# A change to a kernel

A Trainium2 kernel in raw Bass. Each change is traced through the code before it is run; then its result is given, and at the end why.

## The inputs

From the reference program:

~~~python
kernel_name = 'mk_sandwich_d1_jaxref_r8_a56e11'
_drawn_inputs = setup_inputs
def setup_inputs(seed: int=0):
    np.random.seed(seed)
    _w = jnp.asarray
    def _L0_attn_setup():
        import jax, jax.numpy as jnp
        import numpy as np
        DIM = 128
        BATCH = 4
        SEQ = 512
        key = jax.random.key(seed)
        ks = jax.random.split(key, 5)
        s = 1.0 / np.sqrt(DIM)
        x = jax.random.normal(ks[0], (BATCH, SEQ, DIM), dtype=jnp.float32)
        W_in = jax.random.uniform(ks[1], (DIM, DIM), jnp.float32, -s, s)
        b_in = jax.random.uniform(ks[2], (DIM,), jnp.float32, -s, s)
        W_out = jax.random.uniform(ks[3], (DIM, DIM), jnp.float32, -s, s)
        b_out = jax.random.uniform(ks[4], (DIM,), jnp.float32, -s, s)
        decay = jnp.float32(0.25)
        mix = jnp.float32(0.5)
        return {'x': x, 'W_in': W_in, 'b_in': b_in, 'W_out': W_out, 'b_out': b_out, 'decay': decay, 'mix': mix}
    _L0_attn_in = _L0_attn_setup()
    def _L0_ffn_setup():
        import jax, jax.numpy as jnp
        import numpy as np
        E = 8
        TOPK = 2
        D = 128
        F = 512
        B, S = (2, 64)
        def _gmm(x, W, expert_onehot):
            return jnp.einsum('te,td,edf->tf', expert_onehot, x, W)
        key = jax.random.key(seed)
        k1, k2, k3, k4, k5 = jax.random.split(key, 5)
        scale_d = 1.0 / np.sqrt(D)
        scale_f = 1.0 / np.sqrt(F)
        return {'inputs': jax.random.normal(k1, (B, S, D), jnp.float32), 'gate_kernel': jax.random.normal(k2, (D, E), jnp.float32) * scale_d, 'w0': jax.random.normal(k3, (E, D, F), jnp.float32) * scale_d, 'w1': jax.random.normal(k4, (E, D, F), jnp.float32) * scale_d, 'wo': jax.random.normal(k5, (E, F, D), jnp.float32) * scale_f}
    _L0_ffn_in = _L0_ffn_setup()
    _d = {'L0_attn_x': _L0_attn_in['x'], 'L0_attn_W_in': _L0_attn_in['W_in'], 'L0_attn_b_in': _L0_attn_in['b_in'], 'L0_attn_W_out': _L0_attn_in['W_out'], 'L0_attn_b_out': _L0_attn_in['b_out'], 'L0_attn_decay': _L0_attn_in['decay'], 'L0_attn_mix': _L0_attn_in['mix'], 'L0_ffn_gate_kernel': _L0_ffn_in['gate_kernel'], 'L0_ffn_w0': _L0_ffn_in['w0'], 'L0_ffn_w1': _L0_ffn_in['w1'], 'L0_ffn_wo': _L0_ffn_in['wo']}
    _x0 = _d['L0_attn_x']
    _d['L0_attn_x'] = jax.random.normal(jax.random.fold_in(jax.random.key(seed), 1), (8, 512, 128), dtype=_x0.dtype)
    del _x0
    return _d
def setup_inputs(seed=0):
    import zlib
    import numpy as np
    out = dict(_drawn_inputs(seed))
    spreads = {}
    factors = {}
    for name, (base, spread) in spreads.items():
        noise = np.random.default_rng([zlib.crc32(name.encode()), seed]).standard_normal(out[name].shape)
        drawn = base * np.exp(spread * noise) if base else spread * noise
        out[name] = jnp.asarray(drawn.astype(out[name].dtype))
    for name, factor in factors.items():
        out[name] = (out[name] * factor).astype(out[name].dtype)
    return out
~~~

## The kernel

This version passes the check below. Parts that the changes do not touch are left out, as marked.

~~~python
from contextlib import ExitStack
import concourse.bass as bass
from concourse import mybir
F32 = mybir.dt.float32
F32R = mybir.dt.float32r
BF16 = mybir.dt.bfloat16
I32 = mybir.dt.int32
U32 = mybir.dt.uint32
ALU = mybir.AluOpType
ACT = mybir.ActivationFunctionType
AX = mybir.AxisListType
P = 128
B, S, D = 8, 512, 128
E, F, K = 8, 512, 2
T = B * S
G = S // P
FC = F // P
EPS = 1e-5
REGION = T + P
ROW = D + 2
UNROLL = 8
UNROLL_PE = 16
TILES = T * K // P + E - 1
LEAD = -TILES % UNROLL
LEAD_PE = -TILES % UNROLL_PE
SPARE = TILES - T * K // P
NO_PAIR = 2 * K * T
WCOLS = E * F
W_CHUNKS = WCOLS // D
BIAS_ROWS = 96
Y_SLOTS = 4
def sandwich_kernel(nc, x_in, w_in_in, b_in_in, w_out_in, b_out_in, decay_in, mix_in,
                    gate_in, w0_in, w1_in, wo_in, out):
    ctx = ExitStack()
    with ctx:
        def sb(name, shape, dt=F32):
            return ctx.enter_context(nc.sbuf_tensor("sb_" + name, shape, dt))
        def sem(name):
            return ctx.enter_context(nc.semaphore(name))
        def pair(name, shape, dt=F32):
            return [sb(f"{name}{n}", shape, dt) for n in range(2)]
        expert_rows = nc.dram_tensor("expert_rows", [E * REGION + SPARE * P, ROW], F32)
        pair_rows = nc.dram_tensor("pair_rows", [T * K, D], F32)
        x = sb("x", [P, B * G, D])
        w_raw = sb("w_raw", [P, 3 * WCOLS])
# ... lines 46 to 66 left out
        eps = sb("eps", [P, 1])
# ... lines 68 to 71 left out
        token2_i = sb("token2_i", [P, B * G], I32)
# ... lines 73 to 97 left out
        weight = sb("weight", [P, K, B * G])
        denom = sb("denom", [P, B * G])
        weight0_square = sb("weight0_square", [P, B * G])
# ... lines 101 to 113 left out
        y_rows = [early[:, UNROLL * ROW + n * D:UNROLL * ROW + (n + 1) * D]
                  for n in range(Y_SLOTS)]
        x_hi, x_lo = pair("x_hi", [P, P], F32R), pair("x_lo", [P, P], F32R)
        gatedT = pair("gatedT", [P, F])
        silu = [w_raw[:, n * F:(n + 1) * F] for n in (0, 1)]
        gated = [w_raw[:, n * F:(n + 1) * F] for n in (2, 3)]
        y_pair = [sb(f"y_pair{n}", [P, 1], I32) for n in range(Y_SLOTS)]
        pairs_in = w_raw[:, WCOLS:WCOLS + B * G * K * D].rearrange(
            "p (b j k d) -> p b j k d", b=B, j=G, k=K)
        normed4 = [w_raw[:, n * G * D:(n + 1) * G * D].rearrange(
            "p (j d) -> p j d", j=G) for n in (4, 5)]
        scaled_var = pair("scaled_var", [P, G])
        inv4 = pair("inv4_", [P, G])
        stats4, mv4 = pair("stats4_", [P, G, 6]), pair("mv4_", [P, G, 2])
        sd4, rs4, nm4 = pair("sd4_", [P, G]), pair("rs4_", [P, G]), pair("nm4_", [P, G])
        bank = [ctx.enter_context(nc.psum_tensor(f"bank{n}", [P, 512], F32)) for n in range(8)]
        p_xn1T, p_hidden, p_xn2T, p_gate, p_rank = bank[:5]
        p_attn = bank[5:7]
        p_xeT, p_l1, p_l2, p_gatedT = bank[:4]
        p_y = bank[4:6]
        s_x = [sem("x_batch0_in"), sem("x_batch1_in"), sem("x_batch2_in"), sem("x_rest_in")]
        s_small, s_bias_in = sem("small_in"), sem("bias_in")
        s_w_in = [sem("w0_in"), sem("w1_in"), sem("wo_in")]
        s_w_hi = [sem("w0_hi"), sem("w1_hi")]
        s_w_lo = [sem("w0_lo"), sem("w1_lo")]
        s_pool_const, s_pool_step, s_const = sem("pool_const"), sem("pool_step"), sem("const")
        s_wT_ps, s_wT = sem("wT_ps"), sem("wT")
        s_apart = sem("waited_apart")
        names_a = ("stats1 mv1 sd1 rs1 xn1 xn1T_ps shifted mixed hidden_ps hidden states attn_ps "
                   "nm1 nm3 stats2 mv2 sd2 rs2 nm2 normed2 x1 stats3 mv3 sd3 rs3 xn2 "
                   "xn2T_ps xn2T gate_ps gap top8 choice choice_f onehot taken total "
                   "rank_ps rank place4 place")
        a = {n: sem("a_" + n) for n in names_a.split()}
        s_sent = [sem("rows_sent_even"), sem("rows_sent_odd")]
        s_count_ps, s_b, s_table, s_pads = sem("count_ps"), sem("b_step"), sem("table"), sem("pads")
        s_exp = sem("exp")
        names_c = "xeT_ps x_hi x_lo l1_ps l2_ps silu gated gatedT_ps gatedT y_ps y"
        c = {n: sem("c_" + n) for n in names_c.split()}
        s_rows_in = [sem(f"tile_in{n}") for n in range(UNROLL)]
        s_y_sent = [sem(f"y_sent{n}") for n in range(Y_SLOTS)]
        names_d = "weighed m stats mv scaled sd inv rs nm normed out"
        d = {n: sem("d_" + n) for n in names_d.split()}
        s_pairs_in = [sem("pairs_in_even"), sem("pairs_in_odd")]
        s_out = sem("out_written")
        def wait(eng, s, value):
            if not (isinstance(value, int) and value <= 0):
                eng.wait_ge(s, value)
        def wait_apart(eng, s, value):
            eng.wait_ge(s, value).then_inc(s_apart, 1)
        def in_range(n, count):
            return not isinstance(n, int) or 0 <= n < count
        def steps_of(*steps):
            for step, b, n in steps:
                if in_range(b, B):
                    step(b, n)
        def rounds_of_a(eng, a_round):
            for i in (-2, -1, 0, 1):
                a_round(i, i % 2)
            with eng.Fori(2, B - 3, 2) as i:
                for r in (0, 1):
                    a_round(i + r, r)
            for i in range(B - 2, B + 2):
                a_round(i, i % 2)
        def rounds_of_d(eng, a_round):
            for i in (0, 1, 2):
                a_round(i, i % 2)
            with eng.Fori(3, B - 2, 2) as i:
                for r in (0, 1):
                    a_round(i + r, 1 - r)
            for i in (B - 1, B):
                a_round(i, i % 2)
        def rounds_of_tiles(eng, a_round, unroll=UNROLL, lead=LEAD):
            for r in range(unroll - lead):
                a_round(0, r)
            with eng.Fori(unroll, TILES + lead - unroll + 1, unroll) as base:
                for r in range(-lead, unroll - lead):
                    a_round(base, r)
            for r in range(-lead, 3 - lead):
                a_round(TILES + lead, r)
        def chunks_of(n):
            return slice(n * W_CHUNKS, (n + 1) * W_CHUNKS)
        def subtract_hi(eng, n):
            return eng.tensor_tensor(w_parts[:, chunks_of(n), 1, :], w_raw_chunks[:, chunks_of(n)],
                                     w_parts[:, chunks_of(n), 0, :].bitcast(F32), ALU.subtract)
        def x_tile(b):
            return lambda j: x[:, bass.ds(b * G + j, 1), :].rearrange("p o d -> p (o d)")
        def y_of(b, k):
            return pairs_in[:, bass.ds(b, 1), :, k, :].rearrange("p o j d -> p (o j) d")
        def m_tile(b):
            return lambda j: pairs_in[:, bass.ds(b, 1), j, 0, :].rearrange("p o d -> p (o d)")
        def tiles_of(t, b):
            return t[:, bass.ds(b * G, G)]
        def pad_experts(eng, first_expert):
            eng.wait_ge(s_b, 2)
            for e in range(first_expert, E, 2):
                first = eng.value_load(pad_start_i[0:1, e:e + 1], min_val=e * REGION,
                                       max_val=e * REGION + T)
                eng.dma_start(expert_rows[bass.ds(first, P), :], pad_row[:]).then_inc(s_pads, 16)
        block = ctx.enter_context(nc.Block())
        @block.sync
        def _(sp):
            tokens = x_in.rearrange("b (j p) d -> p (b j) d", p=P)
            sp.dma_start(x[:, 0:G], tokens[:, 0:G]).then_inc(s_x[0], 16)
            sp.dma_start(gate[:], gate_in).then_inc(s_small, 16)
            sp.dma_start(b_rows[:], b_out_in.rearrange("(o n) -> o n", o=1).broadcast_to(
                [BIAS_ROWS, D])).then_inc(s_bias_in, 16)
            sp.dma_start(x[:, G:2 * G], tokens[:, G:2 * G]).then_inc(s_x[1], 16)
            sp.wait_ge(s_small, 16 * 6)
            sp.dma_start(x[:, 2 * G:3 * G], tokens[:, 2 * G:3 * G]).then_inc(s_x[2], 16)
            sp.dma_start(x[:, 3 * G:], tokens[:, 3 * G:]).then_inc(s_x[3], 16)
            for n, w in enumerate((w0_in, w1_in)):
                sp.dma_start(w_raw[:, n * WCOLS:(n + 1) * WCOLS].rearrange(
                    "p (e f) -> p e f", e=E), w.rearrange("e d f -> d e f")
                             ).then_inc(s_w_in[n], 16)
            sp.dma_start(w_raw[:, 2 * WCOLS:].rearrange("p (e c n) -> p e c n", e=E, c=FC),
                         wo_in.rearrange("e (c p) n -> p e c n", p=P)).then_inc(s_w_in[2], 16)
            pad_experts(sp, 0)
            sp.wait_ge(s_table, 1)
            def first_row(t):
                return sp.value_load(tile_row_i[0:1, bass.ds(t, 1)], min_val=0,
                                     max_val=E * REGION + (SPARE - 1) * P)
            def load_tile(first, r):
                sp.dma_start(taken_rows[r][:],
                             expert_rows[bass.ds(first, P), :]).then_inc(s_rows_in[r], 16)
            ahead = [first_row(r) for r in range(4)]
            sp.wait_ge(s_pads, 16 * E)
            sp.wait_ge(s_sent[0], 16 * K * G * (B // 2))
            sp.wait_ge(s_sent[1], 16 * K * G * (B // 2) + 16 * SPARE)
            for r in range(UNROLL):
                load_tile(ahead[r] if r < len(ahead) else first_row(r), r)
            for r in range(UNROLL - LEAD):
                sp.wait_ge(c["y"], r + 1)
                load_tile(first_row(UNROLL + r), r)
            with sp.Fori(2 * UNROLL, TILES + LEAD - UNROLL + 1, UNROLL) as base:
                for r in range(-LEAD, UNROLL - LEAD):
                    sp.wait_ge(c["y"], base + (r - UNROLL + 1))
                    load_tile(first_row(base + r), r % UNROLL)
            for n in range(Y_SLOTS):
                sp.wait_ge(s_y_sent[n], 16 * len(range(n, TILES, Y_SLOTS)))
            pairs = pair_rows[:].rearrange("(b j p k) d -> b p j k d", b=B, p=P, k=K)
            def load_pairs(b, par):
                sp.dma_start(pairs_in[:, bass.ds(b, 1)].rearrange("p o j k d -> p (o j k d)"),
                             pairs[bass.ds(b, 1)].rearrange("o p j k d -> (o p) j k d")
                             ).then_inc(s_pairs_in[par], 16)
            for b in (0, 1):
                load_pairs(b, b)
            with sp.Fori(2, B - 1, 2) as b:
                for r in (0, 1):
                    sp.wait_ge(s_pairs_in[r], 8 * b)
                    load_pairs(b + r, r)
            results = out.rearrange("b (j p) d -> b p j d", p=P)
            with sp.Fori(0, B) as b:
                sp.wait_ge(d["out"], b + 1)
                sp.dma_start(results[bass.ds(b, 1)].rearrange("o p j d -> (o p) j d"),
                             tiles_of(x, b)).then_inc(s_out, 16)
            sp.wait_ge(s_out, 16 * B)
        @block.gpsimd
        def _(pool):
            pool.memset(ident[:], 0.0)
            pool.memset(before_b[:], 1.0)
            pool.memset(ones_f[:], 1.0)
            pool.memset(ones_b[:], 1.0)
            pool.memset(pad_row[:], 0.0).then_inc(s_pool_step, 1)
            pool.wait_ge(s_pool_step, 1)
            pool.affine_select(out=ident[:], in_=ident[:], compare_op=ALU.not_equal, fill=1.0,
                               base=0, pattern=[[-1, P]], channel_multiplier=1)
            pool.affine_select(out=before_b[:], in_=before_b[:], compare_op=ALU.is_gt, fill=0.0,
                               base=0, pattern=[[1, P]], channel_multiplier=-1)
            pool.memset(pad_row[:, D:D + 1], float(NO_PAIR))
            pool.iota(expert_i[:], pattern=[[1, E]], base=0, channel_multiplier=0)
            pool.iota(token2_i[:], pattern=[[2 * P, B * G]], base=0, channel_multiplier=2)
            pool.iota(tile_i[:], pattern=[[1, TILES]], base=0,
                      channel_multiplier=0).then_inc(s_pool_const, 1)
            pool.wait_ge(s_pool_const, 1)
            for n in range(SPARE):
                first = E * REGION + n * P
                pool.dma_start(expert_rows[first:first + P, :], pad_row[:]).then_inc(s_sent[1], 16)
            pool.wait_ge(s_w_hi[0], 1)
            subtract_hi(pool, 0).then_inc(s_w_lo[0], 1)
            def a_round(i, par):
                b = i - 2
                if in_range(b, B):
                    wait_apart(pool, a["place"], b + 1)
                    for j in range(G):
                        for k in range(K):
                            pool.indirect_dma_start(
                                expert_rows[:, :],
                                bass.IndirectOffsetOnAxis(ap=place[par][:, k, j:j + 1], axis=0),
                                row[par][:, j, :], None).then_inc(s_sent[par], 16)
            rounds_of_a(pool, a_round)
            def c_round(base, r):
                t = base + (r - 3)
                if in_range(t, TILES):
                    slot = (r - 3) % Y_SLOTS
                    wait_apart(pool, c["y"], t + 1)
                    pool.indirect_dma_start(
                        pair_rows[:, :],
                        bass.IndirectOffsetOnAxis(ap=y_pair[slot][:, 0:1], axis=0),
                        y_rows[slot][:], None, bounds_check=T * K - 1,
                        oob_is_err=False).then_inc(s_y_sent[slot], 16)
            rounds_of_tiles(pool, c_round)
            pool.wait_ge(s_exp, 1)
            def weigh(b, par):
                pool.wait_ge(s_pairs_in[par], 8 * (b - par) + 16)
                rows = y_of(b, 1)
                pool.tensor_tensor(rows, rows, weight[:, 1, bass.ds(b * G, G), None].broadcast_to(
                    [P, G, D]), ALU.mult).then_inc(d["weighed"], 1)
            def add(b, par):
                pool.wait_ge(d["normed"], b + 1)
                pool.tensor_tensor(tiles_of(x, b), tiles_of(x, b), normed4[par],
                                   ALU.add).then_inc(d["out"], 1)
            for b in range(4):
                weigh(b, b % 2)
            with pool.Fori(0, B - 5, 2) as b:
                for r in (0, 1):
                    add(b + r, r)
                    weigh(b + (r + 4), r)
            for b in range(B - 4, B):
                add(b, b % 2)
        @block.scalar
        def _(act):
            for to, of in ((decay, decay_in), (mix, mix_in)):
                act.dma_start(to[:], of.rearrange("(o n) -> o n", o=1).broadcast_to(
                    [P, 1])).then_inc(s_small, 16)
            act.dma_start(w_in[:], w_in_in).then_inc(s_small, 16)
            act.dma_start(w_out[:], w_out_in).then_inc(s_small, 16)
            act.dma_start(b_in[:], b_in_in.rearrange("(p o) -> p o", o=1)).then_inc(s_small, 16)
            act.wait_ge(s_const, 1)
            def root(to, of, name_in, name_out):
                def step(b, n):
                    act.wait_ge(a[name_in], b + 1)
                    act.activation(to[n][:], of[n][:, :, 1], ACT.Sqrt,
                                   bias=eps[:]).then_inc(a[name_out], 1)
                return step
            def normalise(to, of, rs, nm, s_done):
                for j in range(G):
                    last = act.activation(to(j), of(j), ACT.Identity, scale=rs[:, j:j + 1],
                                          bias=nm[:, j:j + 1])
                last.then_inc(s_done, 1)
            root1, root2, root3 = (root(*of) for of in (
                (sd1, mv1, "mv1", "sd1"), (sd2, mv2, "mv2", "sd2"), (sd3, mv3, "mv3", "sd3")))
            def normalise1(b, n):
                act.wait_ge(a["nm1"], b + 1)
                normalise(lambda j: xn1[:, j, :], x_tile(b), rs1[n], nm1[n], a["xn1"])
            def shift(b, n):
                if isinstance(b, int) and b == 0:
                    act.wait_ge(s_const, 2)
                act.wait_ge(a["xn1T_ps"], b + 1)
                act.activation(shifted[:, 1:S], p_xn1T[:, 0:S - 1], ACT.Copy,
                               scale=one_minus_mix[:]).then_inc(a["shifted"], 1)
            def relu(b, n):
                act.wait_ge(a["hidden_ps"], b + 1)
                act.activation(hidden, p_hidden[:], ACT.Relu,
                               bias=b_in[:]).then_inc(a["hidden"], 1)
            def normalise2(b, n):
                act.wait_ge(a["nm2"], b + 1)
                normalise(lambda j: normed2[:, j, :], lambda j: p_attn[n][:, j * D:(j + 1) * D],
                          rs2[n], nm2[n], a["normed2"])
            def normalise3(b, n):
                if n:
                    wait(act, s_sent[1], 8 * K * G * (b - 1) + 16 * SPARE)
                else:
                    wait(act, s_sent[0], 8 * K * G * b)
                act.wait_ge(a["nm3"], b + 1)
                normalise(lambda j: row[n][:, j, 0:D], x_tile(b), rs3[n], nm3[n], a["xn2"])
            def turned(b, n):
                act.wait_ge(a["xn2T_ps"], b + 1)
                act.activation(xn2T[:], p_xn2T[:], ACT.Copy).then_inc(a["xn2T"], 1)
            def a_round(i, par):
                now, one, two, nxt = i, i - 1, i - 2, i + 1
                odd = 1 - par
                steps_of((turned, two, par), (root2, one, odd), (normalise2, one, odd),
                         (normalise1, nxt, odd), (relu, now, par), (root1, i + 2, par),
                         (root3, one, odd), (shift, nxt, odd), (normalise3, one, odd))
# ... lines 388 to 402 left out
                                   ACT.Silu).then_inc(c["silu"], 1)
                t = base + (r - 2)
                if in_range(t, TILES):
                    act.wait_ge(c["gatedT_ps"], t + 1)
                    act.activation(gatedT[r % 2][:], p_gatedT[:],
                                   ACT.Copy).then_inc(c["gatedT"], 1)
            rounds_of_tiles(act, c_round)
            act.wait_ge(a["gap"], B)
            act.activation(weight[:, 1, :], logit_gap[:], ACT.Exp).then_inc(s_exp, 1)
            def d_round(i, par):
                if in_range(i, B):
                    act.wait_ge(d["scaled"], i + 1)
                    act.activation(sd4[par][:], scaled_var[par][:], ACT.Sqrt,
                                   bias=eps[:]).then_inc(d["sd"], 1)
                b = i - 1
                if in_range(b, B):
                    wait(act, d["out"], b - 1)
                    act.wait_ge(d["nm"], b + 1)
                    normalise(lambda j: normed4[1 - par][:, j, :],
                              m_tile(b), rs4[1 - par], nm4[1 - par], d["normed"])
            rounds_of_d(act, d_round)
        @block.vector
        def _(dve):
            dve.memset(eps[:], EPS)
            dve.memset(shifted[:, 0:1], 0.0)
            dve.memset(b_parts[:], 0.0)
            dve.memset(taken[0][:, G, :], 0.0).then_inc(s_const, 1)
            def constants():
                dve.wait_ge(s_pool_const, 1)
                dve.tensor_copy(expert_f[:], expert_i[:])
# ... lines 433 to 436 left out
                dve.tensor_scalar(one_minus_mix[:], mix[:], -1.0, 1.0, ALU.mult,
                                  ALU.add).then_inc(s_const, 1)
                dve.tensor_scalar(decay_row[:].rearrange("p (j n) -> p j n", j=G),
                                  ones_f[:, None, :].broadcast_to([P, G, P]), decay[:], None,
# ... lines 441 to 444 left out
            def split_bias():
# ... lines 446 to 458 left out
                for n in range(3):
                    last = dve.tensor_copy(b_parts[32 * n:32 * n + 1, :],
                                           b_part[n][32 * n:32 * n + 1, :])
                last.then_inc(s_const, 1)
            def stats(to, rows, s_stats):
                for j in range(G):
                    last = dve.bn_stats(to[:, j, :], rows(j))
                last.then_inc(s_stats, 1)
            def mean_var(mv, of, b, s_stats, s_mv):
                wait_apart(dve, s_stats, b + 1)
                for j in range(G):
                    last = dve.bn_aggr(mv[:, j, :], of[:, j, :])
                last.then_inc(s_mv, 1)
            def minus_mean_over_sd(nm, mv, rs, b, s_rs, s_nm):
                dve.wait_ge(s_rs, b + 1)
                dve.scalar_tensor_tensor(out=nm[:], in0=mv[:, :, 0], scalar=-1.0, in1=rs[:],
                                         op0=ALU.mult, op1=ALU.mult).then_inc(s_nm, 1)
            norms = {1: (stats1, mv1, sd1, rs1, nm1), 2: (stats2, mv2, sd2, rs2, nm2),
                     3: (stats3, mv3, sd3, rs3, nm3)}
            def mv_step(k):
                def step(b, n):
                    mean_var(norms[k][1][n], norms[k][0][n], b, a[f"stats{k}"], a[f"mv{k}"])
                return step
            def rs_step(k):
                def step(b, n):
                    dve.wait_ge(a[f"sd{k}"], b + 1)
                    dve.reciprocal(norms[k][3][n][:], norms[k][2][n][:]).then_inc(a[f"rs{k}"], 1)
                return step
            def nm_step(k):
                def step(b, n):
                    minus_mean_over_sd(norms[k][4][n], norms[k][1][n], norms[k][3][n], b,
                                       a[f"rs{k}"], a[f"nm{k}"])
                return step
# ... lines 492 to 494 left out
            def sums1(b, n):
                if isinstance(b, int) and b < len(s_x):
                    dve.wait_ge(s_x[b], 16)
                stats(stats1[n], x_tile(b), a["stats1"])
            def sums2(b, n):
                wait_apart(dve, a["attn_ps"], b + 1)
                stats(stats2[n], lambda j: p_attn[n][:, j * D:(j + 1) * D], a["stats2"])
            def sums3(b, n):
                wait_apart(dve, a["x1"], b + 1)
                stats(stats3[n], x_tile(b), a["stats3"])
            def mix_rows(b, n):
                dve.wait_ge(a["shifted"], b + 1)
                dve.scalar_tensor_tensor(out=mixed, in0=p_xn1T[:], scalar=mix[:], in1=shifted,
                                         op0=ALU.mult, op1=ALU.add).then_inc(a["mixed"], 1)
            def scan(b, n):
                if isinstance(b, int) and b == 0:
                    split_bias()
                dve.wait_ge(a["hidden"], b + 1)
                dve.tensor_tensor_scan(states[:], decay_row[:], hidden, 0.0, ALU.mult,
                                       ALU.add).then_inc(a["states"], 1)
            def residual(b, n):
                dve.wait_ge(a["normed2"], b + 1)
                dve.tensor_tensor(tiles_of(x, b), tiles_of(x, b), normed2[:],
                                  ALU.add).then_inc(a["x1"], 1)
            logits = p_gate[:, 0:G * E].rearrange("p (j e) -> p j e", j=G)
            def top(b, n):
                wait_apart(dve, a["gate_ps"], b + 1)
                for j in range(G):
                    last = dve.max(top8[n][:, j, :], logits[:, j, :])
                last.then_inc(a["top8"], 1)
            def top_experts(b, n):
                wait_apart(dve, a["top8"], b + 1)
                for j in range(G):
                    last = dve.max_index(choice8[n][:, j, :], top8[n][:, j, :], logits[:, j, :])
                last.then_inc(a["choice"], 1)
                dve.tensor_tensor(logit_gap[:, bass.ds(b * G, G)], top8[n][:, :, 1],
                                  top8[n][:, :, 0], ALU.subtract).then_inc(a["gap"], 1)
            def choices(b, n):
                dve.wait_ge(a["choice"], b + 1)
                dve.tensor_copy(choice_f[n][:], choice8[n][:, :, 0:K].rearrange(
                    "p j k -> p k j")).then_inc(a["choice_f"], 1)
            def one_hot(b, n):
                dve.wait_ge(a["choice_f"], b + 1)
                dve.tensor_tensor(
                    onehot[n][:].rearrange("p k j e -> p (k j) e"),
                    expert_f[:, None, :].broadcast_to([P, K * G, E]),
                    choice_f[n][:].rearrange("p k j -> p (k j)")[:, :, None].broadcast_to(
                        [P, K * G, E]), ALU.is_equal).then_inc(a["onehot"], 1)
                dve.tensor_copy(row[n][:, :, D + 1], choice_f[n][:, 0, :])
                dve.tensor_copy(row[n][:, :, D], token2_f[:, bass.ds(b * G, G)])
            def taken_by(b, n):
                dve.wait_ge(a["onehot"], b + 1)
                dve.tensor_tensor(taken[n][:, 0:G, :], onehot[n][:, 0], onehot[n][:, 1],
                                  ALU.add).then_inc(a["taken"], 1)
            def taken_so_far(b, n):
                dve.wait_ge(a["taken"], b + 1)
                with nc.allow_low_precision("whole numbers up to 32"):
                    dve.tensor_reduce(taken[1 - n][:, G, :],
                                      taken[n][:].rearrange("p j e -> p e j"), axis=AX.X,
                                      op=ALU.add).then_inc(a["total"], 1)
            def rank(b, n):
                dve.wait_ge(a["rank_ps"], b + 1)
                dve.tensor_tensor(rank_f[n][:],
                                  p_rank[:, 0:G * E].rearrange("p (j e) -> p j e", j=G),
                                  region_f[:, None, :].broadcast_to([P, G, E]),
                                  ALU.add).then_inc(a["rank"], 1)
            def chosen_rank(b, n):
                dve.wait_ge(a["rank"], b + 1)
                for k in range(K):
                    last = dve.tensor_tensor(place4[n][:, k], onehot[n][:, k], rank_f[n][:],
                                             ALU.mult)
                last.then_inc(a["place4"], 1)
            def places(b, n):
                dve.wait_ge(a["place4"], b + 1)
                with nc.allow_low_precision("whole numbers below 2 ** 24"):
                    dve.tensor_reduce(place[n][:], place4[n][:], axis=AX.X,
                                      op=ALU.add).then_inc(a["place"], 1)
            def a_round(i, par):
                now, one, two, nx2 = i, i - 1, i - 2, i + 2
                odd = 1 - par
                steps_of((mix_rows, now, par), (sums2, one, odd), (means2, one, odd),
                         (inverse2, one, odd), (offset2, one, odd), (sums1, nx2, par),
                         (top, two, par), (means1, nx2, par), (top_experts, two, par),
                         (choices, two, par), (residual, one, odd), (one_hot, two, par),
                         (taken_by, two, par), (sums3, one, odd), (taken_so_far, two, par),
                         (scan, now, par), (inverse1, nx2, par), (means3, one, odd),
                         (rank, two, par), (inverse3, one, odd), (offset1, nx2, par))
                if isinstance(i, int) and i == -2:
                    constants()
                steps_of((offset3, one, odd), (chosen_rank, two, par), (places, two, par))
                if isinstance(i, int) and i == 1:
                    dve.wait_ge(s_w_in[0], 16)
                    dve.tensor_copy(w_parts[:, chunks_of(0), 0, :],
                                    w_raw_chunks[:, chunks_of(0)]).then_inc(s_w_hi[0], 1)
            rounds_of_a(dve, a_round)
            steps = [0]
            def step(ins):
                steps[0] += 1
                ins.then_inc(s_b, 1)
                dve.wait_ge(s_b, steps[0])
# ... lines 595 to 611 left out
            dve.scalar_tensor_tensor(out=tile_row_i[:], in0=tile_f[:], scalar=float(P),
                                     in1=tile_row[:], op0=ALU.mult,
                                     op1=ALU.add).then_inc(s_table, 1)
            dve.wait_ge(s_w_hi[1], 1)
            subtract_hi(dve, 1).then_inc(s_w_lo[1], 1)
            def c_round(base, r):
# ... lines 618 to 623 left out
                if in_range(t, TILES):
                    dve.wait_ge(c["silu"], t + 1)
                    dve.wait_ge(c["l2_ps"], t + 1)
                    dve.tensor_tensor(gated[(r - 1) % 2][:], p_l2[:], silu[(r - 1) % 2][:],
                                      ALU.mult).then_inc(c["gated"], 1)
                t = base + (r - 3)
                if in_range(t, TILES):
                    slot = (r - 3) % Y_SLOTS
                    dve.wait_ge(c["y_ps"], t + 1)
                    wait(dve, s_y_sent[slot],
                         (16 // Y_SLOTS) * base + 16 * ((r - 3) // Y_SLOTS))
                    source = taken_rows[(r - 3) % UNROLL]
                    dve.scalar_tensor_tensor(
                        out=y_pair[slot][:], in0=source[:, D + 1:D + 2],
                        scalar=tile_expert[:, bass.ds(t, 1)], in1=source[:, D:D + 1],
                        op0=ALU.not_equal, op1=ALU.add)
                    dve.tensor_copy(y_rows[slot][:], p_y[(r - 3) % 2][:, 0:D]
                                    ).then_inc(c["y"], 1)
            rounds_of_tiles(dve, c_round)
            dve.wait_ge(s_exp, 1)
            step(dve.tensor_scalar(denom[:], weight[:, 1, :], 1.0, None, ALU.add))
            step(dve.reciprocal(weight[:, 0, :], denom[:]))
            step(dve.tensor_tensor(weight0_square[:], weight[:, 0, :], weight[:, 0, :], ALU.mult))
            def d_round(i, par):
                one, p1 = i - 1, 1 - par
                if in_range(i, B):
                    dve.wait_ge(d["weighed"], i + 1)
                    dve.tensor_tensor(y_of(i, 0), y_of(i, 0), y_of(i, 1),
                                      ALU.add).then_inc(d["m"], 1)
                if in_range(one, B):
                    dve.wait_ge(d["sd"], one + 1)
                    dve.reciprocal(inv4[p1][:], sd4[p1][:]).then_inc(d["inv"], 1)
                if in_range(i, B):
                    wait_apart(dve, d["m"], i + 1)
                    stats(stats4[par], m_tile(i), d["stats"])
                if in_range(one, B):
                    dve.wait_ge(d["inv"], one + 1)
                    dve.tensor_tensor(rs4[p1][:], inv4[p1][:], weight[:, 0, bass.ds(one * G, G)],
                                      ALU.mult).then_inc(d["rs"], 1)
                if in_range(i, B):
                    mean_var(mv4[par], stats4[par], i, d["stats"], d["mv"])
                if in_range(one, B):
                    minus_mean_over_sd(nm4[p1], mv4[p1], rs4[p1], one, d["rs"], d["nm"])
                if in_range(i, B):
                    dve.wait_ge(d["mv"], i + 1)
                    dve.tensor_tensor(scaled_var[par][:], mv4[par][:, :, 1],
                                      weight0_square[:, bass.ds(i * G, G)],
                                      ALU.mult).then_inc(d["scaled"], 1)
            rounds_of_d(dve, d_round)
        @block.tensor
        def _(pe):
            pe.wait_ge(s_pool_const, 1)
            pe.wait_ge(s_small, 16 * 6)
            pe.transpose(p_hidden[:, 0:D], w_in[:], ident[:])
            pe.transpose(p_hidden[:, D:2 * D], w_out[:], ident[:]).then_inc(s_wT_ps, 1)
            def turn1(b, n):
                pe.wait_ge(a["xn1"], b + 1)
                for j in range(G):
                    last = pe.transpose(p_xn1T[:, j * P:(j + 1) * P], xn1[:, j, :], ident[:])
                last.then_inc(a["xn1T_ps"], 1)
            def times_w_in(b, n):
                if isinstance(b, int) and b == 0:
                    pe.wait_ge(s_wT, 1)
                pe.wait_ge(a["mixed"], b + 1)
                pe.matmul(p_hidden[:], w_inT[:], mixed, start=True,
                          stop=True).then_inc(a["hidden_ps"], 1)
            def times_w_out(b, n):
                if isinstance(b, int) and b == 0:
                    pe.wait_ge(s_const, 8)
                pe.wait_ge(a["states"], b + 1)
                pe.matmul(p_attn[n][:], ones_b[0:BIAS_ROWS, :],
                          b_parts[:, None, :].broadcast_to([BIAS_ROWS, G, D]), start=True,
                          stop=False)
                for j in range(G):
                    last = pe.matmul(p_attn[n][:, j * D:(j + 1) * D],
                                     states[:, j * P:(j + 1) * P], w_outT[:], start=False,
                                     stop=(j == G - 1))
                last.then_inc(a["attn_ps"], 1)
            def turn2(b, n):
                pe.wait_ge(a["xn2"], b + 1)
                for j in range(G):
                    last = pe.transpose(p_xn2T[:, j * P:(j + 1) * P], row[n][:, j, 0:D], ident[:])
                last.then_inc(a["xn2T_ps"], 1)
            def times_gate(b, n):
                pe.wait_ge(a["xn2T"], b + 1)
                for j in range(G):
                    last = pe.matmul(p_gate[:, j * E:(j + 1) * E], xn2T[:, j * P:(j + 1) * P],
                                     gate[:], start=True, stop=True)
                last.then_inc(a["gate_ps"], 1)
            def ranks(b, n):
                pe.wait_ge(a["total"], b + 1)
                pe.matmul(p_rank[:, 0:G * E], before_b[:],
                          taken[n][:, 0:G, :].rearrange("p j e -> p (j e)"), start=True,
                          stop=False)
                for j in range(G - 1):
                    pe.matmul(p_rank[:, (j + 1) * E:G * E], ones_b[:],
                              taken[n][:, j:j + 1, :].broadcast_to([P, G - 1 - j, E]),
                              start=False, stop=False)
                pe.matmul(p_rank[:, 0:G * E], ones_b[:],
                          taken[n][:, G:G + 1, :].broadcast_to([P, G, E]), start=False,
                          stop=True).then_inc(a["rank_ps"], 1)
            def a_round(i, par):
                now, two, nxt = i, i - 2, i + 1
                steps_of((turn2, two, par), (times_gate, two, par), (times_w_in, now, par),
                         (ranks, two, par), (turn1, nxt, 1 - par), (times_w_out, now, par))
# ... lines 729 to 733 left out
            def chunk_of(t):
                return pe.value_load(tile_chunk_i[0:1, bass.ds(t, 1)], min_val=0,
                                     max_val=(E - 1) * FC)
            def layer(to, x_hi, x_lo, first_chunk):
                w_hi, w_lo = (w_parts[:, bass.ds(first_chunk, FC), part, :] for part in (0, 1))
                pe.matmul(to, x_hi, w_hi, start=True, stop=False)
                pe.matmul(to, x_lo, w_hi, start=False, stop=False)
                return pe.matmul(to, x_hi, w_lo, start=False, stop=True)
            chunks = {}
            def c_round(base, r):
                first = 0 if isinstance(base, int) and base == 0 else -LEAD_PE
                t = base + r
                if in_range(t, TILES + 1):
                    wait(pe, c["x_lo"], t)
                if in_range(t, TILES):
                    pe.wait_ge(s_rows_in[r % UNROLL],
# ... lines 750 to 753 left out
                if in_range(t, TILES):
# ... lines 755 to 759 left out
                    n = (r - 1) % 2
                    wait(pe, c["silu"], t)
                    layer(p_l1[:], x_hi[n][:], x_lo[n][:], chunks[r]).then_inc(c["l1_ps"], 1)
                    wait(pe, c["gated"], t)
# ... lines 764 to 792 left out
_INS = ["L0_attn_x", "L0_attn_W_in", "L0_attn_b_in", "L0_attn_W_out", "L0_attn_b_out",
        "L0_attn_decay", "L0_attn_mix", "L0_ffn_gate_kernel", "L0_ffn_w0", "L0_ffn_w1",
        "L0_ffn_wo"]
def kernel(**inputs):
# ... lines 797 to 802 left out
    for name in _INS:
        array = np.ascontiguousarray(inputs[name]).reshape(np.shape(inputs[name]) or (1,))
        arrays["in_" + name] = array
        args.append(nc.dram_tensor("in_" + name, array.shape, _mybir.dt.from_np(array.dtype),
                                   kind="ExternalInput").ap())
    out = nc.dram_tensor("out_dram", (B, S, D), F32, kind="ExternalOutput").ap()
# ... lines 809 to 812 left out
~~~

## The check

Each version is built for the chip and then run in the instruction-level simulator with its race detector on. The run must end, and the outputs must be finite and agree with the reference within bounds. A version can fail by a data race, a semaphore race, a deadlock, NaN or inf, wrong values, a read of memory that it has not written, or a refusal by the build. The simulator fills memory that was never written with NaN and refuses most reads of bytes that still belong to an earlier tile.

## Change 1, to the kernel above

~~~diff
--- before.py
+++ after.py
@@ -29,6 +29,7 @@
 W_CHUNKS = WCOLS // D
 BIAS_ROWS = 96
 Y_SLOTS = 4
+GROUPS = ((0, 1), (1, 3), (3, 5), (5, 7), (7, 8))
 def sandwich_kernel(nc, x_in, w_in_in, b_in_in, w_out_in, b_out_in, decay_in, mix_in,
                     gate_in, w0_in, w1_in, wo_in, out):
     ctx = ExitStack()
@@ -120,12 +121,12 @@
         y_pair = [sb(f"y_pair{n}", [P, 1], I32) for n in range(Y_SLOTS)]
         pairs_in = w_raw[:, WCOLS:WCOLS + B * G * K * D].rearrange(
             "p (b j k d) -> p b j k d", b=B, j=G, k=K)
-        normed4 = [w_raw[:, n * G * D:(n + 1) * G * D].rearrange(
-            "p (j d) -> p j d", j=G) for n in (4, 5)]
-        scaled_var = pair("scaled_var", [P, G])
-        inv4 = pair("inv4_", [P, G])
-        stats4, mv4 = pair("stats4_", [P, G, 6]), pair("mv4_", [P, G, 2])
-        sd4, rs4, nm4 = pair("sd4_", [P, G]), pair("rs4_", [P, G]), pair("nm4_", [P, G])
+        normed4 = w_raw[:, 0:B * G * D].rearrange(
+            "p (n d) -> p n d", d=D)
+        stats4 = sb("stats4", [P, B * G, 6])
+        mv4 = sb("mv4", [P, B * G, 2])
+        scaled_var, sd4, inv4, rs4, nm4 = (sb(n, [P, B * G]) for n in (
+            "scaled_var", "sd4", "inv4", "rs4", "nm4"))
         bank = [ctx.enter_context(nc.psum_tensor(f"bank{n}", [P, 512], F32)) for n in range(8)]
         p_xn1T, p_hidden, p_xn2T, p_gate, p_rank = bank[:5]
         p_attn = bank[5:7]
@@ -151,9 +152,9 @@
         c = {n: sem("c_" + n) for n in names_c.split()}
         s_rows_in = [sem(f"tile_in{n}") for n in range(UNROLL)]
         s_y_sent = [sem(f"y_sent{n}") for n in range(Y_SLOTS)]
-        names_d = "weighed m stats mv scaled sd inv rs nm normed out"
+        names_d = "out_end m stats mv scaled sd inv rs nm normed out"
         d = {n: sem("d_" + n) for n in names_d.split()}
-        s_pairs_in = [sem("pairs_in_even"), sem("pairs_in_odd")]
+        s_pairs_in = [sem(f"pairs_in{n}") for n in range(len(GROUPS))]
         s_out = sem("out_written")
         def wait(eng, s, value):
             if not (isinstance(value, int) and value <= 0):
@@ -174,14 +175,6 @@
                     a_round(i + r, r)
             for i in range(B - 2, B + 2):
                 a_round(i, i % 2)
-        def rounds_of_d(eng, a_round):
-            for i in (0, 1, 2):
-                a_round(i, i % 2)
-            with eng.Fori(3, B - 2, 2) as i:
-                for r in (0, 1):
-                    a_round(i + r, 1 - r)
-            for i in (B - 1, B):
-                a_round(i, i % 2)
         def rounds_of_tiles(eng, a_round, unroll=UNROLL, lead=LEAD):
             for r in range(unroll - lead):
                 a_round(0, r)
@@ -197,10 +190,8 @@
                                      w_parts[:, chunks_of(n), 0, :].bitcast(F32), ALU.subtract)
         def x_tile(b):
             return lambda j: x[:, bass.ds(b * G + j, 1), :].rearrange("p o d -> p (o d)")
-        def y_of(b, k):
-            return pairs_in[:, bass.ds(b, 1), :, k, :].rearrange("p o j d -> p (o j) d")
-        def m_tile(b):
-            return lambda j: pairs_in[:, bass.ds(b, 1), j, 0, :].rearrange("p o d -> p (o d)")
+        def sums(n):
+            return pairs_in[:, n // G, n % G, 0, :]
         def tiles_of(t, b):
             return t[:, bass.ds(b * G, G)]
         def pad_experts(eng, first_expert):
@@ -250,23 +241,20 @@
                     load_tile(first_row(base + r), r % UNROLL)
             for n in range(Y_SLOTS):
                 sp.wait_ge(s_y_sent[n], 16 * len(range(n, TILES, Y_SLOTS)))
-            pairs = pair_rows[:].rearrange("(b j p k) d -> b p j k d", b=B, p=P, k=K)
-            def load_pairs(b, par):
-                sp.dma_start(pairs_in[:, bass.ds(b, 1)].rearrange("p o j k d -> p (o j k d)"),
-                             pairs[bass.ds(b, 1)].rearrange("o p j k d -> (o p) j k d")
-                             ).then_inc(s_pairs_in[par], 16)
-            for b in (0, 1):
-                load_pairs(b, b)
-            with sp.Fori(2, B - 1, 2) as b:
-                for r in (0, 1):
-                    sp.wait_ge(s_pairs_in[r], 8 * b)
-                    load_pairs(b + r, r)
-            results = out.rearrange("b (j p) d -> b p j d", p=P)
-            with sp.Fori(0, B) as b:
-                sp.wait_ge(d["out"], b + 1)
-                sp.dma_start(results[bass.ds(b, 1)].rearrange("o p j d -> (o p) j d"),
-                             tiles_of(x, b)).then_inc(s_out, 16)
-            sp.wait_ge(s_out, 16 * B)
+            pairs = pair_rows[:].rearrange("(b p n) d -> p b (n d)", b=B, p=P)
+            for g, (first, end) in enumerate(GROUPS):
+                sp.dma_start(pairs_in[:, first:end].rearrange("p b j k d -> p b (j k d)"),
+                             pairs[:, first:end]).then_inc(s_pairs_in[g], 16)
+            results = out.rearrange("b (j p) d -> p b j d", p=P)
+            for g, (first, end) in enumerate(GROUPS):
+                if g < len(GROUPS) - 1:
+                    sp.wait_ge(d["out"], g + 1)
+                else:
+                    sp.wait_ge(d["out_end"], 1)
+                sp.dma_start(results[:, first:end],
+                             x[:, first * G:end * G].rearrange("p (b j) d -> p b j d", j=G)
+                             ).then_inc(s_out, 16)
+            sp.wait_ge(s_out, 16 * len(GROUPS))
         @block.gpsimd
         def _(pool):
             pool.memset(ident[:], 0.0)
@@ -281,7 +269,8 @@
                                base=0, pattern=[[1, P]], channel_multiplier=-1)
             pool.memset(pad_row[:, D:D + 1], float(NO_PAIR))
             pool.iota(expert_i[:], pattern=[[1, E]], base=0, channel_multiplier=0)
-            pool.iota(token2_i[:], pattern=[[2 * P, B * G]], base=0, channel_multiplier=2)
+            pool.iota(token2_i[:].rearrange("p (b j) -> p b j", b=B),
+                      pattern=[[K * S, B], [K, G]], base=0, channel_multiplier=K * G)
             pool.iota(tile_i[:], pattern=[[1, TILES]], base=0,
                       channel_multiplier=0).then_inc(s_pool_const, 1)
             pool.wait_ge(s_pool_const, 1)
@@ -312,24 +301,10 @@
                         y_rows[slot][:], None, bounds_check=T * K - 1,
                         oob_is_err=False).then_inc(s_y_sent[slot], 16)
             rounds_of_tiles(pool, c_round)
-            pool.wait_ge(s_exp, 1)
-            def weigh(b, par):
-                pool.wait_ge(s_pairs_in[par], 8 * (b - par) + 16)
-                rows = y_of(b, 1)
-                pool.tensor_tensor(rows, rows, weight[:, 1, bass.ds(b * G, G), None].broadcast_to(
-                    [P, G, D]), ALU.mult).then_inc(d["weighed"], 1)
-            def add(b, par):
-                pool.wait_ge(d["normed"], b + 1)
-                pool.tensor_tensor(tiles_of(x, b), tiles_of(x, b), normed4[par],
-                                   ALU.add).then_inc(d["out"], 1)
-            for b in range(4):
-                weigh(b, b % 2)
-            with pool.Fori(0, B - 5, 2) as b:
-                for r in (0, 1):
-                    add(b + r, r)
-                    weigh(b + (r + 4), r)
-            for b in range(B - 4, B):
-                add(b, b % 2)
+            for g, (first, end) in enumerate(GROUPS[:-1]):
+                pool.wait_ge(d["normed"], g + 1)
+                pool.tensor_tensor(x[:, first * G:end * G], x[:, first * G:end * G],
+                                   normed4[:, first * G:end * G], ALU.add).then_inc(d["out"], 1)
         @block.scalar
         def _(act):
             for to, of in ((decay, decay_in), (mix, mix_in)):
@@ -409,18 +384,21 @@
             rounds_of_tiles(act, c_round)
             act.wait_ge(a["gap"], B)
             act.activation(weight[:, 1, :], logit_gap[:], ACT.Exp).then_inc(s_exp, 1)
-            def d_round(i, par):
-                if in_range(i, B):
-                    act.wait_ge(d["scaled"], i + 1)
-                    act.activation(sd4[par][:], scaled_var[par][:], ACT.Sqrt,
-                                   bias=eps[:]).then_inc(d["sd"], 1)
-                b = i - 1
-                if in_range(b, B):
-                    wait(act, d["out"], b - 1)
-                    act.wait_ge(d["nm"], b + 1)
-                    normalise(lambda j: normed4[1 - par][:, j, :],
-                              m_tile(b), rs4[1 - par], nm4[1 - par], d["normed"])
-            rounds_of_d(act, d_round)
+            def root4(g, first, end):
+                act.wait_ge(d["scaled"], g + 1)
+                act.activation(sd4[:, first * G:end * G], scaled_var[:, first * G:end * G],
+                               ACT.Sqrt, bias=eps[:]).then_inc(d["sd"], 1)
+            def normalise4(g, first, end):
+                act.wait_ge(d["nm"], g + 1)
+                for n in range(first * G, end * G):
+                    last = act.activation(normed4[:, n, :], sums(n), ACT.Identity,
+                                          scale=rs4[:, n:n + 1], bias=nm4[:, n:n + 1])
+                last.then_inc(d["normed"], 1)
+            for g, (first, end) in enumerate(GROUPS):
+                root4(g, first, end)
+                if g:
+                    normalise4(g - 1, *GROUPS[g - 1])
+            normalise4(len(GROUPS) - 1, *GROUPS[-1])
         @block.vector
         def _(dve):
             dve.memset(eps[:], EPS)
@@ -644,32 +622,62 @@
             step(dve.tensor_scalar(denom[:], weight[:, 1, :], 1.0, None, ALU.add))
             step(dve.reciprocal(weight[:, 0, :], denom[:]))
             step(dve.tensor_tensor(weight0_square[:], weight[:, 0, :], weight[:, 0, :], ALU.mult))
-            def d_round(i, par):
-                one, p1 = i - 1, 1 - par
-                if in_range(i, B):
-                    dve.wait_ge(d["weighed"], i + 1)
-                    dve.tensor_tensor(y_of(i, 0), y_of(i, 0), y_of(i, 1),
-                                      ALU.add).then_inc(d["m"], 1)
-                if in_range(one, B):
-                    dve.wait_ge(d["sd"], one + 1)
-                    dve.reciprocal(inv4[p1][:], sd4[p1][:]).then_inc(d["inv"], 1)
-                if in_range(i, B):
-                    wait_apart(dve, d["m"], i + 1)
-                    stats(stats4[par], m_tile(i), d["stats"])
-                if in_range(one, B):
-                    dve.wait_ge(d["inv"], one + 1)
-                    dve.tensor_tensor(rs4[p1][:], inv4[p1][:], weight[:, 0, bass.ds(one * G, G)],
-                                      ALU.mult).then_inc(d["rs"], 1)
-                if in_range(i, B):
-                    mean_var(mv4[par], stats4[par], i, d["stats"], d["mv"])
-                if in_range(one, B):
-                    minus_mean_over_sd(nm4[p1], mv4[p1], rs4[p1], one, d["rs"], d["nm"])
-                if in_range(i, B):
-                    dve.wait_ge(d["mv"], i + 1)
-                    dve.tensor_tensor(scaled_var[par][:], mv4[par][:, :, 1],
-                                      weight0_square[:, bass.ds(i * G, G)],
-                                      ALU.mult).then_inc(d["scaled"], 1)
-            rounds_of_d(dve, d_round)
+            def sum_pairs(g, first, end):
+                dve.wait_ge(s_pairs_in[g], 16)
+                for n in range(first * G, end * G):
+                    last = dve.scalar_tensor_tensor(
+                        out=sums(n), in0=pairs_in[:, n // G, n % G, 1, :],
+                        scalar=weight[:, 1, n:n + 1], in1=sums(n), op0=ALU.mult, op1=ALU.add)
+                last.then_inc(d["m"], 1)
+            def stats_of(g, first, end):
+                dve.wait_ge(d["m"], g + 1)
+                for n in range(first * G, end * G):
+                    last = dve.bn_stats(stats4[:, n, :], sums(n))
+                last.then_inc(d["stats"], 1)
+            def aggregate(g, first, end):
+                dve.wait_ge(d["stats"], g + 1)
+                for n in range(first * G, end * G):
+                    last = dve.bn_aggr(mv4[:, n, :], stats4[:, n, :])
+                last.then_inc(d["mv"], 1)
+            def scaled(g, first, end):
+                dve.wait_ge(d["mv"], g + 1)
+                dve.tensor_tensor(scaled_var[:, first * G:end * G], mv4[:, first * G:end * G, 1],
+                                  weight0_square[:, first * G:end * G],
+                                  ALU.mult).then_inc(d["scaled"], 1)
+            def inverse(g, first, end):
+                dve.wait_ge(d["sd"], g + 1)
+                dve.reciprocal(inv4[:, first * G:end * G],
+                               sd4[:, first * G:end * G]).then_inc(d["inv"], 1)
+            def scale(g, first, end):
+                dve.wait_ge(d["inv"], g + 1)
+                dve.tensor_tensor(rs4[:, first * G:end * G], inv4[:, first * G:end * G],
+                                  weight[:, 0, first * G:end * G], ALU.mult).then_inc(d["rs"], 1)
+            def offset(g, first, end):
+                dve.wait_ge(d["rs"], g + 1)
+                dve.scalar_tensor_tensor(out=nm4[:, first * G:end * G],
+                                         in0=mv4[:, first * G:end * G, 0], scalar=-1.0,
+                                         in1=rs4[:, first * G:end * G], op0=ALU.mult,
+                                         op1=ALU.mult).then_inc(d["nm"], 1)
+            for g in range(len(GROUPS) + 1):
+                now, before = (g, *GROUPS[g % len(GROUPS)]), (g - 1, *GROUPS[g - 1])
+                if g < len(GROUPS):
+                    sum_pairs(*now)
+                if g:
+                    inverse(*before)
+                if g < len(GROUPS):
+                    stats_of(*now)
+                if g:
+                    scale(*before)
+                if g < len(GROUPS):
+                    aggregate(*now)
+                if g:
+                    offset(*before)
+                if g < len(GROUPS):
+                    scaled(*now)
+            first, end = GROUPS[-1]
+            dve.wait_ge(d["normed"], len(GROUPS))
+            dve.tensor_tensor(x[:, first * G:end * G], x[:, first * G:end * G],
+                              normed4[:, first * G:end * G], ALU.add).then_inc(d["out_end"], 1)
         @block.tensor
         def _(pe):
             pe.wait_ge(s_pool_const, 1)
~~~

### Trace

1. Hunks in order.
 - `GROUPS` gives five batch ranges covering 0..8.
 - `normed4` moves to `w_raw[:, 0:4096]`; `stats4`, `mv4` and five small tensors become single full-width buffers.
 - Semaphores: `weighed` is replaced by `out_end`, and `s_pairs_in` goes from 2 to 5.
 - `rounds_of_d`, `y_of` and `m_tile` go; `sums(n)` arrives.
 - sync: pair loads and result stores become one DMA per group.
 - gpsimd: the `token2_i` iota is repatterned; `weigh` and its waits go; residual adds run per group for four groups.
 - scalar: `root4` and `normalise4` run per group.
 - vector: a per-group pipeline, plus the last residual add.

2. Pair numbering. The iota is `pattern=[[K * S, B], [K, G]]`, `channel_multiplier=K * G`, so for b, j, p the value is 1024b + 2j + 8p. The load view `"(b p n) d -> p b (n d)"` with b=8, p=128 leaves n = 8192/1024 = 8, hence row 1024b + 8p + n. In `pairs_in` n is (j k), so n = 2j + k. The scatter adds 0 or 1 through `not_equal`. For b=0, j=3, p=127 the row is 1016+6+k = 1022 or 1023; for b=7 the largest is 8191, equal to `T * K - 1`. Each token owns two distinct rows, and `NO_PAIR` = 16384 remains out of range. Layout and numbering agree.

3. Where does `token2_f` get its values? Its copy lies in the partly omitted `constants`; a whole-tensor copy keeps column b*4+j, which is how `token2_f[:, bass.ds(b * G, G)]` reads it. The iota output, split `"p (b j) -> p b j"`, fills those same 32 columns.

4. Pair-load shapes. The destination `pairs_in[:, first:end]` rearranged `"p b j k d -> p b (j k d)"` is [128, n, 1024]. The source `pairs[:, first:end]` slices axis 1 of `p b (n d)`, which is b: [128, n, 1024]. For group (1,3) both are [128, 2, 1024]. Dim 0 is the partition on the SBUF side. This DMA is well formed.

5. Result-store shapes. The view is `results = out.rearrange("b (j p) d -> b p j d", p=P)`, so its axes are b=8, p=128, j=4, d=128. The new statement slices `results[:, first:end]`. Which axis is axis 1 here? It is p, not b. For group (0,1) the destination is [8, 1, 4, 128]: partition row 0 of every batch, 4096 elements. The source is `x[:, first * G:end * G].rearrange("p (b j) d -> p b j d", j=G)`: [128, 1, 4, 128], 65536 elements.

6. Could the two sides still match for another group? Group (1,3): destination [8, 2, 4, 128], 8192 elements; source [128, 2, 4, 128], 131072. Group (7,8): destination [8, 1, 4, 128] against [128, 1, 4, 128]. The leading counts are 8 and 128 every time, a factor of 16. In the removed code the view was indexed `results[bass.ds(b, 1)]`, taking axis 0, then regrouped as `(o p) j d`, which gave [128, 4, 128] on both sides. The new slice wants axes p b j d, as the pair view has, and the view printed above it does not provide them.

7. What follows? A copy between 4096 and 65536 elements has no element-to-element meaning, so `dma_start` on the first group is where a shape check would refuse while the kernel is being built. Were it accepted, the destinations of all groups together would cover only `out` p-rows 0..7 of 128, leaving most of the output unwritten. Neither route gives a correct result. The Trainium skill does not say how a mismatched DMA is rejected.

8. Remaining places: the `normed4` overlay. Columns 0..4095 cover `silu` and `gated` (0..2047) and former w0 data. ACT writes `normed4` only after `d["nm"]`, reached through `s_pairs_in`, which SP raises after waiting for every `s_y_sent`; those follow the last tile's matmuls. `pairs_in` begins at `WCOLS` = 4096 and runs 8192 columns, ending at 12288, so the two do not overlap.

9. The removed `pool.wait_ge(s_exp, 1)` guarded the weight read in `weigh`. That read is now on vector, after its own `dve.wait_ge(s_exp, 1)`. `weight[:, 0]` and `weight0_square` pass through `step`, which waits on `s_b` each time.

10. Vector pipeline. At g=0, `sum_pairs` waits `s_pairs_in[0]` for 16, then `stats_of` waits m≥1, `aggregate` stats≥1, `scaled` mv≥1. At g=1, `inverse` waits sd≥1, which `root4(0)` raises after scaled≥1; `scale` waits inv≥1 and `offset` rs≥1. At g=5 only the `before` steps run, on group 4. ACT does root4(0), root4(1), normalise4(0); root4(1) needs scaled≥2, the end of vector's g=1 trip, which needs only sd≥1. There is no cycle. The same-engine dependencies carry these semaphore waits, as the Trainium skill's VectorE page requires.

11. Is the algebra kept? `sums(n)` = y1·weight1 + y0, with a [P,1] scalar `weight[:, 1, n:n + 1]`. All operands are SBUF tensors starting at partition 0, so the quadrant hazard does not arise. Each `sums(n)` is an exact in-place write.

12. Residual adds: gpsimd handles groups 0..3 after normed≥1..4, touching `x` columns 0..27. Vector handles 28..31 after normed≥5. SP waits out≥1..4, then out_end≥1. These agree. Semaphores total about 106, and the small buffers grow little more than 1 KiB per partition.

13. Weighing. The synchronization and arithmetic hold, but the output store pairs [8, n, 4, 128] with [128, n, 4, 128] on every group. It is met on every build, at the first result DMA, before any simulation. The forecast is a refusal by the build over the operand shapes; wrong or unwritten output is the distant second should the builder let it by.

Verdict before the run: the build refuses it (chance of passing: 3 in 100).

### Result

The version passed the check. It also gave the right result on a Trainium2 chip.

## Why change 1 passed

A near version failed with a semaphore race:

~~~text
SemaphoreRace: DVE (I-2397) increments semaphore 198:d_out from 4 to 5 and is not ordered after SP (I-537)'s wait for it >= 1, which can be met by Pool (I-814) (incremented it to 1) and also by this update: on hardware the wait may pass after either.
~~~

From that version to this one:

~~~diff
--- before.py
+++ after.py
@@ -153,5 +153,5 @@
         s_rows_in = [sem(f"tile_in{n}") for n in range(UNROLL)]
         s_y_sent = [sem(f"y_sent{n}") for n in range(Y_SLOTS)]
-        names_d = "m stats mv scaled sd inv rs nm normed out"
+        names_d = "out_end m stats mv scaled sd inv rs nm normed out"
         d = {n: sem("d_" + n) for n in names_d.split()}
         s_pairs_in = [sem(f"pairs_in{n}") for n in range(len(GROUPS))]
@@ -248,5 +248,8 @@
             results = out.rearrange("b (j p) d -> p b j d", p=P)
             for g, (first, end) in enumerate(GROUPS):
-                sp.wait_ge(d["out"], g + 1)
+                if g < len(GROUPS) - 1:
+                    sp.wait_ge(d["out"], g + 1)
+                else:
+                    sp.wait_ge(d["out_end"], 1)
                 sp.dma_start(results[:, first:end],
                              x[:, first * G:end * G].rearrange("p (b j) d -> p b j d", j=G)
@@ -675,5 +678,5 @@
             dve.wait_ge(d["normed"], len(GROUPS))
             dve.tensor_tensor(x[:, first * G:end * G], x[:, first * G:end * G],
-                              normed4[:, first * G:end * G], ALU.add).then_inc(d["out"], 1)
+                              normed4[:, first * G:end * G], ALU.add).then_inc(d["out_end"], 1)
         @block.tensor
         def _(pe):
~~~

The riskiest spot is the final adds, which run on two engines. Pool adds groups 0 to 3 and raises `d["out"]` four times. Vector adds the last group after `dve.wait_ge(d["normed"], len(GROUPS))`. That wait follows ScalarE's `normalise4` only, so nothing orders Vector's add after any of Pool's four.

In the near version both engines incremented `d["out"]`, and SP waited for `g + 1`. The message says so: SP's wait for it >= 1 can be met by Pool (I-814) or by DVE (I-2397). If Vector came first, SP could store `x` columns 0..3 before Pool had added them. The rule comes from the message: an increment that is ordered neither after a wait nor after the increments that the wait counts must not be able to meet it.

Here Vector raises `d["out_end"]`, and SP uses `sp.wait_ge(d["out_end"], 1)` for the last group only. Pool alone raises `d["out"]`, so each value from 1 to 4 names one group.

The store is well formed too: `results = out.rearrange("b (j p) d -> p b j d", p=P)` makes axis 1 the batch, so group (1,3) gives [128, 2, 4, 128] on both sides.

The trace in hindsight. Step 5 went wrong. It quoted `"b (j p) d -> b p j d"`, which is the removed line; the added line reads `results = out.rearrange("b (j p) d -> p b j d", p=P)`. The quotation was never checked against the + line. With it, `results[:, first:end]` slices b, as in the pair load. The [8, n, 4, 128] counts in steps 6, 7 and 13, and the unwritten rows, are false.

Step 12 listed the waits on out and out_end correctly, and its 106 semaphores recount. It never asked why the last add needs its own semaphore: `normed` reaching 5 says nothing about Pool's adds.

No step covered the removed `wait(act, d["out"], b - 1)`, which guarded reuse of two `normed4` slots. It is not needed now, since `normed4` has 32 distinct rows.

To carry over. When a change splits the final work between two engines, check that SP's wait on a shared semaphore cannot be met by the other engine's unordered increment. Before counting a DMA's shape, confirm that the quoted view is the added line and not the removed one.
